# A change to a kernel

A Trainium2 kernel in raw Bass. Each change is traced through the code before it is run; then its result is given, and at the end why.

## The inputs

From the reference program:

~~~python
kernel_name = 'mk_seq_postln_d1_jaxref_r4_c45933'
_drawn_inputs = setup_inputs
def setup_inputs(seed: int=0):
    np.random.seed(seed)
    _w = jnp.asarray
    def _L0_attn_setup():
        import jax, jax.numpy as jnp
        import numpy as np
        K_FACTOR = 0.5
        key = jax.random.key(seed)
        k1, k2, k3, k4 = jax.random.split(key, 4)
        B, S, H, I = (1, 512, 1024, 2752)
        x = jax.random.normal(k1, (B, S, H), dtype=jnp.float32)
        w_gate = jax.random.normal(k2, (I, H), dtype=jnp.float32) * 0.02
        w_up = jax.random.normal(k3, (I, H), dtype=jnp.float32) * 0.02
        w_down = jax.random.normal(k4, (H, I), dtype=jnp.float32) * 0.02
        return {'x': x, 'w_gate': w_gate, 'w_up': w_up, 'w_down': w_down}
    _L0_attn_in = _L0_attn_setup()
    def _L0_ffn_setup():
        import jax, jax.numpy as jnp
        import numpy as np
        LORA_SCALING = 1.0 / 2.0
        def _qlora_linear(x, wq, A, B):
            w = jnp.tile(wq, (1, 4))
            base = x @ w.T
            lora = x @ A.T @ B.T
            return base + lora * LORA_SCALING
        key = jax.random.key(seed)
        ks = jax.random.split(key, 10)
        d, h, r = (1024, 2752, 2)
        return {'x': jax.random.normal(ks[0], (16, 1, d), dtype=jnp.float32), 'w1q': jax.random.normal(ks[1], (h, d // 4), dtype=jnp.float32) * 0.02, 'a1': jax.random.normal(ks[2], (r, d), dtype=jnp.float32) * 0.02, 'b1': jax.random.normal(ks[3], (h, r), dtype=jnp.float32) * 0.02, 'w3q': jax.random.normal(ks[4], (h, d // 4), dtype=jnp.float32) * 0.02, 'a3': jax.random.normal(ks[5], (r, d), dtype=jnp.float32) * 0.02, 'b3': jax.random.normal(ks[6], (h, r), dtype=jnp.float32) * 0.02, 'w2q': jax.random.normal(ks[7], (d, h // 4), dtype=jnp.float32) * 0.02, 'a2': jax.random.normal(ks[8], (r, h), dtype=jnp.float32) * 0.02, 'b2': jax.random.normal(ks[9], (d, r), dtype=jnp.float32) * 0.02}
    _L0_ffn_in = _L0_ffn_setup()
    _d = {'L0_attn_x': _L0_attn_in['x'], 'L0_attn_w_gate': _L0_attn_in['w_gate'], 'L0_attn_w_up': _L0_attn_in['w_up'], 'L0_attn_w_down': _L0_attn_in['w_down'], 'L0_ffn_w1q': _L0_ffn_in['w1q'], 'L0_ffn_a1': _L0_ffn_in['a1'], 'L0_ffn_b1': _L0_ffn_in['b1'], 'L0_ffn_w3q': _L0_ffn_in['w3q'], 'L0_ffn_a3': _L0_ffn_in['a3'], 'L0_ffn_b3': _L0_ffn_in['b3'], 'L0_ffn_w2q': _L0_ffn_in['w2q'], 'L0_ffn_a2': _L0_ffn_in['a2'], 'L0_ffn_b2': _L0_ffn_in['b2']}
    _x0 = _d['L0_attn_x']
    _d['L0_attn_x'] = jax.random.normal(jax.random.fold_in(jax.random.key(seed), 1), (2, 1024, 1024), dtype=_x0.dtype)
    del _x0
    return _d
def setup_inputs(seed=0):
    import zlib
    import numpy as np
    out = dict(_drawn_inputs(seed))
    spreads = {}
    factors = {'L0_ffn_a1': 8.0,
     'L0_ffn_b1': 8.0,
     'L0_ffn_a3': 8.0,
     'L0_ffn_b3': 8.0,
     'L0_ffn_a2': 8.0,
     'L0_ffn_b2': 8.0}
    for name, (base, spread) in spreads.items():
        noise = np.random.default_rng([zlib.crc32(name.encode()), seed]).standard_normal(out[name].shape)
        drawn = base * np.exp(spread * noise) if base else spread * noise
        out[name] = jnp.asarray(drawn.astype(out[name].dtype))
    for name, factor in factors.items():
        out[name] = (out[name] * factor).astype(out[name].dtype)
    return out
~~~

## The kernel

This version passes the check below. Parts that the changes do not touch are left out, as marked.

~~~python
from contextlib import ExitStack
import concourse.bass as bass
from concourse import mybir
F32 = mybir.dt.float32
F32R = mybir.dt.float32r
I8 = mybir.dt.int8
I16 = mybir.dt.int16
I32 = mybir.dt.int32
ALU = mybir.AluOpType
ACT = mybir.ActivationFunctionType
AX = mybir.AxisListType
RMAX = bass.bass_isa.ReduceOp.max
P = 128
TOK, H, I = 2048, 1024, 2752
TB = 512
NB = TOK // TB
NT = TB // P
KH = H // P
CW = 344
# ... lines 20 to 26 left out
EPS = 1e-5
# ... lines 28 to 32 left out
IQ = I // Q4
CQ = -(-IQ // P)
# ... lines 35 to 37 left out
R = 2
LORA = 0.5
STEPS = (CQ - 1) * Q4 + Q4 // 2
IB = (CQ - 1) * Q4 * P + Q4 // 2 * PAIR
LR = 96
# ... lines 43 to 48 left out
def steps_of(c):
    return Q4 if c < CQ - 1 else Q4 // 2
def place(m):
    c = m // Q4
    return c, m - Q4 * c, rows_of(c)
class Steps:
# ... lines 55 to 60 left out
    def done(self):
        self.eng.wait_ge(self.sem, self.base + self.n)
    def done_apart(self, passed):
        self.done()
        self.eng.sem_inc(passed, 1)
# ... lines 66 to 72 left out
def program(nc, xT, xtok, wg, wu, wd, w13, w2, a13, a2, b1, b3, b2, out):
    x1 = nc.dram_tensor("x1", (NB, P, NT, H), F32, kind="Internal").ap()
    with ExitStack() as ctx:
# ... lines 76 to 131 left out
        mv = sb("mv", [P, NT, 2], F32, 4)
        ve = sb("ve", [P, NT], F32, 4)
        mhalf = sb("mhalf", [P, NT], F32, 4)
        rstd = sb("rstd", [P, NT], F32, 4)
        nbias = sb("nbias", [P, NT], F32, 4)
# ... lines 137 to 144 left out
        w2h = put("w2h", [P, CQ, H], F32R)
        b13 = put("b13", [P, IB], F32R)
        b2s = put("b2s", [P, H], F32R)
        a2s = put("a2s", [P, STEPS, 2 * R], F32R)
        a2raw = put("a2raw", [P, STEPS, R], F32)
        a13s = put("a13s", [P, KH, 2 * R], F32)
        keep = put("keep", [P, 2], F32)
        t2s = put("t2s", [P, TB], F32R)
        assert over["at"] <= at["hTh"]
        over["at"] = at["xTh"]
        w2l = put("w2l", [P, CQ, H], F32R)
        w2_in_place = sb("w2_in_place", [P, CQ, H], F32, 4, offset=at["w2l"])
# ... lines 157 to 171 left out
        h2h = put("h2h", [P, 2, TB], F32R)
        h2l = put("h2l", [P, 2, TB], F32R)
# ... lines 174 to 184 left out
        hqh = put("hqh", [P, CQ, TB], F32R)
        hql = put("hql", [P, CQ, TB], F32R)
        assert over["at"] <= at["junkd"]
        banks = [bank(f"bank{i}") for i in range(8)]
# ... lines 189 to 193 left out
        hi_done, lo_done, pe_used = sem("hi_done"), sem("lo_done"), sem("pe_used")
# ... lines 195 to 201 left out
        x_in, ve_ready, rstd_ready, nb_ready, norm_done, x1_out = (
            sem("x_in"), sem("ve_ready"), sem("rstd_ready"), sem("nb_ready"), sem("norm_done"), sem("x1_out"))
# ... lines 204 to 207 left out
        x1t_done, x1t_ready, t1_done, l_ready = sem("x1t_done"), sem("x1t_ready"), sem("t1_done"), sem("l_ready")
        gg_done, uu_done, s_done, h_done, f_done = (
            sem("gg_done"), sem("uu_done"), sem("s_done"), sem("h_done"), sem("f_done"))
        hh_done, hl_done, t2_done, t2_ready = sem("hh_done"), sem("hl_done"), sem("t2_done"), sem("t2_ready")
        qh_done, ql_done, e_done, e_evac, y_in, out_done = (
            sem("qh_done"), sem("ql_done"), sem("e_done"), sem("e_evac"), sem("y_in"), sem("out_done"))
        passed_dve, passed_pool, passed_pe, passed_sp = (
            sem("passed_dve"), sem("passed_pool"), sem("passed_pe"), sem("passed_sp"))
        exact_s = sem("exact_s")
        consts, dve_s, act_s, pool_s = sem("consts"), sem("dve_s"), sem("act_s"), sem("pool_s")
        block = ctx.enter_context(nc.Block())
        LAST_D = USED2 - ND
        def used_base(b, first):
            return 0 if first else USED0 + USEDB * (b - 1)
        def landed(base, i):
            return 4 * base + 16 * (i // 4) + 16
        def free_g(i, b, first):
            return (used_base(b, first) + i - 4 + 1) if (i >= 4 or not first) else None
        def free_d(i, base):
            return base + i - 4 + 1
        def free_u(i, base, first):
            if first or i >= 4:
# ... lines 230 to 232 left out
        def _(sp):
            def load(slot, dst, src, free):
                if free is not None:
                    sp.wait_ge(pe_used, free)
                sp.sem_inc(passed_sp, 1)
                sp.dma_start(dst, src).then_inc(raw_in[slot], 16)
            def load_gu_piece(w, chunk, i, free):
                c, s = i % 4 * 2 * CW, slice(i % 4 * 2 * CW, (i % 4 + 1) * 2 * CW)
                load(i % 4, w_in_place[:, s],
                     w[bass.ds(chunk, 1), :, c:c + 2 * CW].rearrange("o p n -> (o p) n"), free)
            def load_head(b, base, first):
                for i in range(4):
                    for k in (2 * i, 2 * i + 1):
                        if not first:
                            sp.wait_ge(pe_used, base - 4 + i + 1)
                        sp.sem_inc(passed_sp, 1)
# ... lines 249 to 261 left out
            def load_d(base, meanwhile=None):
                def piece(c, d, free, rows=P):
                    s = slice(d % 4 * 512, (d % 4 + 1) * 512)
# ... lines 265 to 267 left out
                if meanwhile is not None:
# ... lines 269 to 276 left out
            def x_tiles(b1, used):
                sp.wait_ge(pe_used, used)
                sp.sem_inc(passed_sp, 1)
                sp.dma_start(y[:, :, :], xtok[bass.ds(b1, 1), :, :, :].rearrange("o p t h -> (o p) t h"))\
# ... lines 281 to 300 left out
            def load_b():
                sp.wait_ge(b_zero, 1)
                for g in range(3):
                    for i, (src, c0) in enumerate(((b1, 0), (b3, 0), (b2, IB), (b2, IB))):
                        r0 = 32 * g + R * (i % 2)
                        sp.dma_start(braw[r0:r0 + R, c0:c0 + src.shape[1]], src).then_inc(b_in, 16)
            def load_xa(b, tiles=range(NT)):
                sp.wait_ge(x1_out, 16 * NT * (b + 1))
                for t in tiles:
                    if t >= 2 or not (isinstance(b, int) and b == 0):
                        sp.wait_ge(x1t_done, NT * b + t - 1)
                    sp.sem_inc(passed_sp, 1)
                    sp.dma_start(xa[:, t % 2, :], x1[bass.ds(b, 1), :, t, :].rearrange("o p h -> (o p) h"))\
                        .then_inc(xa_in[t % 2], 16)
            def load_13(b, chunks):
                base = USED2 + NW13 * b
                for c in chunks:
                    first = isinstance(b, int) and b == 0
                    for i in range(4):
                        w, k = i // 2, i % 2
                        s, m = (c % 2) * 4 + i, steps_of(c) * rows_of(c)
                        if first and c < 2:
                            if c == i == 0:
                                sp.wait_ge(b_ready, 4)
                                sp.wait_ge(pe_used, down_done_with("w13h", "hTh"))
                        else:
                            sp.wait_ge(pe_used, base + 4 * (c - 1))
                        sp.sem_inc(passed_sp, 1)
                        sp.wait_ge(hi_done, base + 4 * (c - 1) + i + 1)
                        sp.sem_inc(passed_sp, 1)
                        sp.dma_start(w13_in_place[:, s, 0:m], w13[c, w, k, :, 0:m])\
                            .then_inc(raw_in[i], 16)
            def load_y(b):
                sp.wait_ge(x1_out, 16 * NT * NB)
                if isinstance(b, int) and b == 0:
                    pass
                else:
                    sp.wait_ge(out_done, 16 * NT * b)
                sp.sem_inc(passed_sp, 1)
# ... lines 340 to 345 left out
            load_13(0, range(2, CQ))
            load_y(0)
            with sp.Fori(1, NB) as b:
                load_13(b, (0,))
                load_xa(b)
                load_13(b, range(1, CQ))
                load_y(b)
            sp.wait_ge(out_done, 16 * NT * NB)
        @block.gpsimd
        def _(pool):
# ... lines 356 to 361 left out
            nc.gpsimd.memset(mhalf[:], -0.5).then_inc(pool_s, 1)
# ... lines 363 to 368 left out
            def low_gu_piece(n, i):
                s = slice((i % 4) * 2 * CW, (i % 4 + 1) * 2 * CW)
# ... lines 371 to 383 left out
            def low_d(base):
                def one(n, d, rows):
                    s = slice((d % 4) * 512, (d % 4 + 1) * 512)
                    low(n, wh[0:rows, s], wl[0:rows, s], w_in_place[0:rows, s])
                for d in range(4):
                    one(base + d, d, rows_in(NC - 1 - d // 2))
                with pool.Fori(1, ND // 4) as g:
                    for d in range(4):
                        one(base + 4 * g + d, d, P)
            def flagged(b):
                pool.wait_ge(bad_ready, b + 1)
                pool.sem_inc(passed_pool, 1)
                nc.gpsimd.partition_all_reduce(flag[:, 0:1], bad[:, 0:1], P, RMAX).then_inc(flag_ready, 1)
            def inv_std(b1):
                pool.wait_ge(ve_ready, b1 + 1)
                nc.gpsimd.tensor_tensor(rstd[:], ve[:], mhalf[:], ALU.pow).then_inc(rstd_ready, 1)
            low_head(0, 0)
            low_gu(0, 4)
            for i in range(8):
                low_gu_piece(NG + i, i)
            for j in range(NJ):
                for t in range(NT):
                    if j < NJ - 2:
                        low_gu_piece(NG + 4 * (j + 2) + t, t)
                    w = w0[:, j, t, :]
                    pool.wait_ge(u0_copied, 4 * j + t + 1)
                    nc.gpsimd.tensor_tensor(w, w, s0[:, j, t, :], ALU.mult).then_inc(w0_ready, 1)
            flagged(0)
            with pool.Fori(1, NB) as b:
# ... lines 413 to 420 left out
                inv_std(b - 1)
                low_gu(base_u, 4)
            for d in range(ND):
                sl = slice((d % 4) * 512, (d % 4 + 1) * 512)
                rows = rows_in(NC - 1 - d // 2)
                low(LAST_D + d, wh[0:rows, sl], wl[0:rows, sl], w_in_place[0:rows, sl])
                if d == 4:
# ... lines 428 to 430 left out
                    nc.gpsimd.affine_select(out=keep[:, 0:1], in_=keep[:, 0:1], compare_op=ALU.is_ge, fill=0.0,
                                            base=R - 1, pattern=[[0, 1]], channel_multiplier=-1).then_inc(keep_ready, 1)
                    nc.gpsimd.affine_select(out=keep[:, 1:2], in_=keep[:, 1:2], compare_op=ALU.is_ge, fill=0.0,
                                            base=-R, pattern=[[0, 1]], channel_multiplier=1).then_inc(keep_ready, 1)
                    nc.gpsimd.memset(t2s[0:LR, :].bitcast(F32), 0.0).then_inc(keep_ready, 1)
                if d == 19:
                    pool.wait_ge(pe_used, down_done_with("braw", "hTl"))
                    nc.gpsimd.memset(braw[0:LR, :], 0.0).then_inc(b_zero, 1)
                if d == 28:
                    pool.wait_ge(pe_used, max(down_done_with("lg", "hTh"), down_done_with("lu", "hTl")))
                    nc.gpsimd.memset(lg[0:LR, :].bitcast(F32), 0.0).then_inc(keep_ready, 1)
                    nc.gpsimd.memset(lu[0:LR, :].bitcast(F32), 0.0).then_inc(keep_ready, 1)
                if d >= ND - NW2:
                    e = d - (ND - NW2)
                    c, sl, rows = e // 2, slice((e % 2) * 512, (e % 2 + 1) * 512), rows_of(e // 2)
                    pool.wait_ge(w2_hi, e + 1)
                    less(w2h[0:rows, c, sl], w2l[0:rows, c, sl], w2_in_place[0:rows, c, sl], w2_lo)
            def low_13(b, c, i):
                s, m = (c % 2) * 4 + i, steps_of(c) * rows_of(c)
                low(USED2 + NW13 * b + 4 * c + i, w13h[:, s, 0:m], w13l[:, s, 0:m], w13_in_place[:, s, 0:m])
            def steps_2(b, last):
                def low_h(m):
                    rows = place(m)[2]
                    pool.wait_ge(hh_done, STEPS * b + m + 1)
                    nc.gpsimd.tensor_tensor(h2l[0:rows, m % 2, :], h2[0:rows, m % 2, :],
                                            h2h[0:rows, m % 2, :].bitcast(F32), ALU.subtract).then_inc(hl_done, 1)
                def low_q(c):
                    rows = rows_of(c)
                    pool.wait_ge(qh_done, CQ * b + c + 1)
                    nc.gpsimd.tensor_tensor(hql[0:rows, c, :], fold[0:rows, :], hqh[0:rows, c, :].bitcast(F32),
                                            ALU.subtract).then_inc(ql_done, 1)
                for m in range(STEPS):
                    c, q, _ = place(m)
                    if c < CQ - 1:
# ... lines 465 to 468 left out
                    if m:
                        low_h(m - 1)
                    if q == 0 and c:
                        low_q(c - 1)
                    if m == 5:
                        inv_std(NB + b - 1)
                low_h(STEPS - 1)
                low_q(CQ - 1)
            for i in range(4):
                low_13(0, 0, i)
            steps_2(0, False)
            with pool.Fori(1, NB - 1) as b:
# ... lines 481 to 486 stand in the diff
            def high(count, slot, hi, piece):
                act.wait_ge(raw_in[slot], count)
                nc.scalar.copy(hi, piece).then_inc(hi_done, 1)
            def high_gu_piece(count, i):
                s = slice((i % 4) * 2 * CW, (i % 4 + 1) * 2 * CW)
                high(count, i % 4, wh[:, s], w_in_place[:, s])
            def high_d(base, d):
                rows = rows_in(NC - 1 - d // 2)
                s = slice((d % 4) * 512, (d % 4 + 1) * 512)
# ... lines 496 to 501 left out
            def evac(b, j, p, base):
                for t in range(NT):
                    if t < NT - 1:
                        act.wait_ge(g_done, 3 * NJ * b + 3 * j + t + 1)
                    else:
                        act.wait_ge(pe_used, base + 4 * j + 4)
                    if isinstance(b, int) and b == 0:
                        dst = s0[:, bass.ds(j, 1), t, :].rearrange("p o n -> p (o n)")
                    else:
                        dst = v[:, t, bass.ds(j * CW, CW)]
                    nc.scalar.activation(dst, banks[4 * p + t][:, 0:CW], ACT.Silu)\
# ... lines 513 to 530 left out
            def search(b, piece, fourth=True):
                for r in range(ROUNDS):
# ... lines 533 to 542 left out
                    act.sem_inc(signs, 1)
                    if fourth:
                        piece()
            def turned(b, j, p):
                for m, c in enumerate(SETS[j]):
                    act.wait_ge(t_done, NC * b + c + 1)
                    if c == YC and not (isinstance(b, int) and b == 0):
                        act.wait_ge(x1_out, 16 * NT * b)
                    rows = rows_in(c)
                    nc.scalar.copy(hTh[0:rows, c, :], banks[4 * p + m][0:rows, :]).then_inc(t_hi, 1)
# ... lines 553 to 566 left out
            def norm(b1, n, dst, sent):
                act.wait_ge(nb_ready, n + 1)
                for t in range(NT):
                    norm_tile(t)
                for t in range(NT):
                    send_tile(n, t, b1, dst, sent)
            def norm_tile(t):
                nc.scalar.activation(y[:, t, :], y[:, t, :], ACT.Identity, scale=rstd[:, t:t + 1],
                                     bias=nbias[:, t:t + 1]).then_inc(norm_done, 1)
            def send_tile(n, t, b1, dst, sent):
                act.wait_ge(norm_done, NT * n + t + 1)
                act.dma_start(dst[bass.ds(b1, 1), :, t, :].rearrange("o p h -> (o p) h"), y[:, t, :])\
                    .then_inc(sent, 16)
# ... lines 580 to 585 left out
            def copy_u(j, t):
                if t < NT - 1:
                    act.wait_ge(u_done, 3 * j + t + 1)
                else:
                    act.wait_ge(pe_used, NG + 4 * j + 4)
                nc.scalar.copy(w0[:, j, t, :], banks[4 * (j % 2) + t][:, 0:CW]).then_inc(u0_copied, 1)
# ... lines 592 to 625 left out
            for d in range(3, ND):
                high_d(last_d, d)
                if d == 29:
                    act.wait_ge(b_in, 16 * 12)
                    nc.scalar.mul(b13[0:LR, :], braw[0:LR, 0:IB], LORA).then_inc(b_ready, 1)
                    nc.scalar.mul(b2s[0:LR, :], braw[0:LR, IB:IB + H], LORA).then_inc(b_ready, 1)
                if d >= ND - NW2 - 2 and d < ND - 2:
# ... lines 633 to 635 left out
                    c, sl, rows = e // 2, slice((e % 2) * 512, (e % 2 + 1) * 512), rows_of(e // 2)
                    act.wait_ge(w2_raw[e], 16)
                    nc.scalar.copy(w2h[0:rows, c, sl], w2_in_place[0:rows, c, sl]).then_inc(w2_hi, 1)
            def high_13(b, c, i):
                s, m = (c % 2) * 4 + i, steps_of(c) * rows_of(c)
                high(4 * (USED2 + NW13 * b) + 16 * (c + 1), i, w13h[:, s, 0:m], w13_in_place[:, s, 0:m])
            def turned_x(b, t):
                act.wait_ge(x1t_done, NT * b + t + 1)
                if not (isinstance(b, int) and b == 0 and t == 0):
                    act.wait_ge(t1_done, NT * b + t)
                    act.wait_ge(l_fold, NT * b + t)
                for i in range(2):
                    nc.scalar.copy(x1T[:, 4 * i:4 * i + 4, :].rearrange("p k t -> p (k t)"), banks[5 + i][:, :])\
                        .then_inc(x1t_ready, 1)
            def steps_2(b, last, before):
                def high_h(m):
                    rows = place(m)[2]
                    act.wait_ge(h_done, STEPS * b + m + 1)
                    if m >= 2:
                        act.wait_ge(t2_done, STEPS * b + m - 1)
                    nc.scalar.copy(h2h[0:rows, m % 2, :], h2[0:rows, m % 2, :]).then_inc(hh_done, 1)
                def high_q(c):
                    rows = rows_of(c)
                    act.wait_ge(f_done, CQ * b + c + 1)
                    nc.scalar.copy(hqh[0:rows, c, :], fold[0:rows, :]).then_inc(qh_done, 1)
                for m in range(STEPS):
                    c, q, rows = place(m)
                    if c < CQ - 1:
# ... lines 664 to 667 left out
                    act.wait_ge(gg_done, STEPS * b + m + 1)
                    if m >= 2:
                        act.wait_ge(h_done, STEPS * b + m - 1)
                    nc.scalar.activation(sg[0:rows, m % 2, :], banks[2 * (m % 2)][0:rows, :], ACT.Silu).then_inc(s_done, 1)
# ... lines 672 to 676 left out
                    if m == 8:
                        act.wait_ge(nb_ready, NB + b)
                    if 0 <= t < NT and m % 2 == 0:
                        norm_tile(t)
                    elif 0 <= t < NT:
                        send_tile(NB + b - 1, t, *before)
                high_h(STEPS - 1)
                high_q(CQ - 1)
            for i in range(4):
                high_13(0, 0, i)
            for t in range(NT):
                turned_x(0, t)
            steps_2(0, False, (NB - 1, x1, x1_out))
            for t in range(NT):
                turned_x(1, t)
            with act.Fori(1, NB - 1) as b:
                steps_2(b, False, (b - 1, out, out_done))
# ... lines 694 to 700 stand in the diff
            es = Steps(dve, exact_s)
            EXACT = 2 + 31 * (5 + NT) + NT + 1 + NT * (1 + 7 * NJ)
            V = nc.vector
            dve.sem_inc(g_freed, 8)
            dve.sem_inc(u_freed, 8)
            dve.wait_ge(consts, 2)
            def step(ins):
                st.mark(ins)
            def take_gate_0():
                with dve.Fori(0, NJ) as j:
                    st.loop(j, NT)
                    for t in range(NT):
                        dve.wait_ge(g_freed, 8 + 4 * j + t + 1)
                        s = s0[:, bass.ds(j, 1), t, :].rearrange("p o n -> p (o n)")
                        step(V.scalar_tensor_tensor(out=v[:, t, bass.ds(j * CW, CW)], in0=s, scalar=-1.0, in1=s,
                                                    op0=ALU.mult, op1=ALU.max, accum_out=mags[:, t, bass.ds(j, 1)]))
                    st.end(NT, NJ)
            def take_gate(b):
                with dve.Fori(0, NJ // 2) as jj:
                    st.loop(jj, 16)
                    for q in range(2):
                        for t in range(NT):
                            dve.wait_ge(g_freed, 8 + 4 * NJ * b + 8 * jj + 4 * q + t + 1)
                            s = v[:, t, bass.ds((2 * jj + q) * CW, CW)]
                            step(V.tensor_scalar(sgn[:, t, bass.ds((2 * jj + q) * CW, CW)], s, 0.0, 2.0,
                                                 ALU.is_ge, ALU.mult))
                            st.done()
                            step(V.scalar_tensor_tensor(out=s, in0=s, scalar=-1.0, in1=s, op0=ALU.mult, op1=ALU.max,
                                                        accum_out=mags[:, t, bass.ds(2 * jj + q, 1)]))
                    st.end(16, NJ // 2)
            def say_probe():
                st.done()
                V.tensor_scalar(negt[:], tc[:, 0, :], -1.0, None, ALU.mult).then_inc(probe, 1)
            def count(b, r):
                say_probe()
                for t in (0, 1):
                    step(V.tensor_scalar(junkd[:, :], v[:, t, :], tc[:, 0, t:t + 1], None, ALU.is_lt, ALU.add,
# ... lines 738 to 740 left out
                step(V.tensor_tensor(sadd[:], ssum[:, :, 0], ssum[:, :, 1], ALU.add))
                st.done()
                step(V.tensor_scalar(sadd[:], sadd[:], -0.5, I / 2 - 0.25, ALU.mult, ALU.add))
                st.done()
                step(V.tensor_scalar(tc[:, 1, 2:4], sadd[:], 12582912.0, -12582912.0, ALU.add, ALU.add))
                st.done()
            def search(b):
                st.done()
                step(V.tensor_reduce(le[:, 0, :], mags[:], AX.X, ALU.add))
                st.done()
                step(V.tensor_scalar(tc[:, 0, :], le[:, 0, :], 0.75 / I, None, ALU.mult))
                step(V.memset(lc[:], 0.0))
                step(V.tensor_scalar(hc[:, 0, :], le[:, 0, :], 2.001 / I, None, ALU.mult))
                step(V.memset(hc[:, 1, :], float(I)))
                for r in range(ROUNDS):
# ... lines 756 to 758 left out
                    step(V.scalar_tensor_tensor(out=qa[:], in0=le[:], scalar=BIG, in1=tc[:], op0=ALU.mult, op1=ALU.max))
                    step(V.scalar_tensor_tensor(out=qb[:], in0=le[:], scalar=BIG, in1=tc[:], op0=ALU.mult, op1=ALU.min))
# ... lines 761 to 767 left out
                    step(V.tensor_scalar(qb[:, 0, :], lc[:, 1, :], -1.0, KEEP_FROM + 4.0, ALU.mult, ALU.add))
# ... lines 769 to 777 left out
                for t in range(NT):
# ... lines 779 to 790 left out
                    step(V.tensor_scalar(junkd[:, :], v[:, t, :], tc[:, 0, t:t + 1], None, ALU.is_lt, ALU.add,
# ... lines 792 to 797 left out
                dve.sem_inc(passed_dve, 1)
# ... lines 799 to 801 left out
                with dve.Else():
                    dve.sem_inc(exact_s, EXACT)
            def exact():
# ... lines 805 to 807 left out
                with dve.Fori(0, 31) as i:
# ... lines 809 to 812 left out
                    for t in range(NT):
                        es.mark(V.tensor_scalar(junkd[:, :], v[:, t, :], le[:, 0, t:t + 1], None, ALU.is_lt, ALU.add,
# ... lines 815 to 818 left out
                    es.mark(V.tensor_tensor(taken[:], taken[:], bit[:], ALU.mult))
# ... lines 820 to 824 left out
                for t in range(NT):
                    es.mark(V.tensor_scalar(junkd[:, :], v[:, t, :], tc[:, 0, t:t + 1], None, ALU.is_lt, ALU.add,
                                            accum_out=tc[:, 1, t:t + 1]))
                    es.done()
                es.mark(V.tensor_scalar(qa[:, 0, :], tc[:, 1, :], -1.0, float(KEEP_FROM), ALU.mult, ALU.add))
                eq, nth = scr[:, 0:CW], scr[:, CW:2 * CW]
                for t in range(NT):
                    es.mark(V.memset(carry[:], 0.0))
                    with dve.Fori(0, NJ) as j:
# ... lines 834 to 838 left out
                        es.mark(V.tensor_tensor_scan(nth, eq, eq, carry[:, 0:1], ALU.add, ALU.max))
                        es.done()
                        es.mark(V.tensor_copy(carry[:], nth[:, CW - 1:CW]))
                        es.mark(V.scalar_tensor_tensor(out=eq, in0=nth, scalar=qa[:, 0, t:t + 1], in1=eq, op0=ALU.is_le,
                                                       op1=ALU.mult))
                        es.done()
                        es.mark(V.tensor_scalar(eq, eq, -1.0, 1.0, ALU.mult, ALU.add))
                        es.done()
                        es.mark(V.tensor_tensor(s, s, eq, ALU.mult))
                        es.done()
                        es.mark(V.scalar_tensor_tensor(out=s, in0=eq, scalar=-1.0, in1=s, op0=ALU.add, op1=ALU.add))
# ... lines 850 to 852 left out
            def take_down(b1, used):
                dve.wait_ge(x_in, 16 * (b1 + 1))
                for n in range(2):
                    for t in range(NT):
                        if t < NT - 1:
                            dve.wait_ge(d_done, 6 * b1 + 3 * n + t + 1)
                        else:
                            dve.wait_ge(pe_used, used + ND - 1 + n)
# ... lines 861 to 873 stand in the diff
                dve.wait_ge(rstd_ready, n + 1)
                V.scalar_tensor_tensor(out=nbias[:], in0=mv[:, :, 0], scalar=-1.0, in1=rstd[:], op0=ALU.mult,
                                       op1=ALU.mult).then_inc(nb_ready, 1)
            def masked(b, j):
                for t in range(NT):
                    s, g = v[:, t, j * CW:(j + 1) * CW], sgn[:, t, j * CW:(j + 1) * CW]
                    st.done()
                    step(V.scalar_tensor_tensor(out=s, in0=s, scalar=tc[:, 0, t:t + 1], in1=s, op0=ALU.is_ge,
                                                op1=ALU.mult))
                    st.done()
                    step(V.scalar_tensor_tensor(out=s, in0=g, scalar=-1.0, in1=s, op0=ALU.add, op1=ALU.mult))
            def take_up(b, used, bias=None):
                masked(b, 0)
                for j in range(NJ):
                    for t in range(NT):
# ... lines 889 to 892 left out
                        else:
                            dve.wait_ge(pe_used, used + 4 * j + 4)
                        V.tensor_tensor(s, banks[4 * (j % 2) + t][:, 0:CW], s, ALU.mult).then_inc(u_freed, 1)
                    if j < NJ - 1:
                        masked(b, j + 1)
                    if j == 1 and bias is not None:
                        norm_bias(bias)
                    turned(b, j)
            def turned(b, j):
                for m, c in enumerate(SETS[j]):
                    rows = rows_in(c)
                    dve.wait_ge(t_hi, NC * b + c + 1)
                    V.tensor_tensor(hTl[0:rows, c, :], banks[4 * (j % 2) + m][0:rows, :],
                                    hTh[0:rows, c, :].bitcast(F32), ALU.subtract).then_inc(t_lo, 1)
            def take_w0():
                for j in range(NJ):
                    for t in range(NT):
                        s = v[:, t, j * CW:(j + 1) * CW]
                        dve.wait_ge(w0_ready, 4 * j + t + 1)
                        V.scalar_tensor_tensor(out=s, in0=s, scalar=tc[:, 0, t:t + 1], in1=w0[:, j, t, :],
                                               op0=ALU.is_ge, op1=ALU.mult).then_inc(u_freed, 1)
# ... lines 914 to 922 left out
            with dve.Fori(1, NB) as b:
# ... lines 924 to 930 left out
                norm_sums(b - 1)
# ... lines 932 to 934 left out
            step(V.tensor_copy(a2s[:, :, 0:R], a2raw[:, :, :]))
            st.done()
            V.tensor_tensor(a2s[:, :, R:2 * R], a2raw[:, :, :], a2s[:, :, 0:R].bitcast(F32), ALU.subtract)\
                .then_inc(a_ready, 1)
            dve.wait_ge(b_ready, 2)
            V.scalar_tensor_tensor(out=b13[64:LR, :], in0=braw[64:LR, 0:IB], scalar=LORA,
                                   in1=b13[64:LR, :].bitcast(F32), op0=ALU.mult, op1=ALU.subtract).then_inc(b_ready, 1)
            V.scalar_tensor_tensor(out=b2s[64:LR, :], in0=braw[64:LR, IB:IB + H], scalar=LORA,
                                   in1=b2s[64:LR, :].bitcast(F32), op0=ALU.mult, op1=ALU.subtract).then_inc(b_ready, 1)
            take_down(NB - 1, LAST_D)
            def fold_x(b, t):
                dve.wait_ge(x1t_ready, 2 * (NT * b + t + 1))
                if t == 0 and not (isinstance(b, int) and b == 0):
                    dve.wait_ge(uu_done, STEPS * b)
# ... lines 949 to 952 left out
                tt = slice(t * P, (t + 1) * P)
                step(V.tensor_copy(xsh[:, :, tt], xf[:]))
                st.done()
                step(V.tensor_tensor(xsl[:, :, tt], xf[:], xsh[:, :, tt].bitcast(F32), ALU.subtract))
            def low_rank_x(b):
                dve.wait_ge(t1_done, NT * (b + 1))
                n = 2 * R
                step(V.tensor_copy(th[0:n, :], banks[7][0:n, :]))
                st.done()
                step(V.tensor_tensor(tl[0:n, :], banks[7][0:n, :], th[0:n, :].bitcast(F32), ALU.subtract))
                st.done()
                for i, dst in enumerate((lg, lu)):
                    for p0, src in ((0, th), (32, tl), (64, th)):
                        step(V.tensor_scalar(dst[p0:p0 + n, :], src[0:n, :].bitcast(F32), keep[0:n, i:i + 1], None,
                                             ALU.mult))
                st.done()
                dve.sem_inc(l_ready, 1)
            def steps_2(b):
                for m in range(STEPS):
                    c, q, rows = place(m)
                    dve.wait_ge(uu_done, STEPS * b + m + 1)
                    dve.wait_ge(s_done, STEPS * b + m + 1)
                    if m >= 2:
                        dve.wait_ge(hl_done, STEPS * b + m - 1)
                    st.done()
                    V.tensor_tensor(h2[0:rows, m % 2, :], banks[2 * (m % 2) + 1][0:rows, :], sg[0:rows, m % 2, :],
                                    ALU.mult).then_inc(h_done, 1)
                    dve.wait_ge(h_done, STEPS * b + m + 1)
                    last = q == steps_of(c) - 1
                    ins = None
                    if q == 1:
                        if c:
                            dve.wait_ge(ql_done, CQ * b + c)
                        ins = V.tensor_tensor(fold[0:rows, :], h2[0:rows, 0, :], h2[0:rows, 1, :], ALU.add)
                    elif q > 1:
                        st.done()
                        ins = V.tensor_tensor(fold[0:rows, :], fold[0:rows, :], h2[0:rows, m % 2, :], ALU.add)
                    if last:
                        ins.then_inc(f_done, 1)
                        dve.wait_ge(f_done, CQ * b + c + 1)
                    elif ins is not None:
                        step(ins)
                    if 1 <= m <= NT:
                        norm_sums(NB + b - 1, [m - 1])
                    if m == 7:
                        norm_bias(NB + b - 1)
            def low_rank_h(b):
                n = 2 * R
                dve.wait_ge(t2_done, STEPS * (b + 1))
                step(V.tensor_copy(t2s[0:n, :], banks[4][0:n, :]))
                step(V.tensor_copy(t2s[64:64 + n, :], banks[4][0:n, :]))
                st.done()
                V.tensor_tensor(t2s[32:32 + n, :], banks[4][0:n, :], t2s[0:n, :].bitcast(F32), ALU.subtract)\
                    .then_inc(t2_ready, 1)
            def take_out(b, t):
                if t == 0:
                    dve.wait_ge(y_in, 16 * (b + 1))
                for n in range(2):
                    dve.wait_ge(e_done, 2 * NT * b + 2 * t + n + 1)
                    s = y[:, t, n * 512:(n + 1) * 512]
                    V.tensor_tensor(s, banks[2 * (t % 2) + n][:, :], s, ALU.add).then_inc(e_evac, 1)
            dve.wait_ge(keep_ready, 5)
            for t in range(NT):
                fold_x(0, t)
            low_rank_x(0)
            def block_2(b):
                steps_2(b)
# ... lines 1020 to 1028 stand in the diff
            with dve.Fori(1, NB - 1) as b:
                st.loop(b - 1, per)
                block_2(b)
                st.end(per, NB - 2)
            steps_2(NB - 1)
# ... lines 1034 to 1042 stand in the diff
            def three(dst, ah, al, bh, bl, start, stop):
                nc.tensor.matmul(dst, ah, bh, start=start, stop=False)
                nc.tensor.matmul(dst, ah, bl, start=False, stop=False)
                return nc.tensor.matmul(dst, al, bh, start=False, stop=stop)
            def chunk(b, base, jj, q, done, first_waits, inside=None, takes_x=False):
                for i in range(4):
                    pe.wait_ge(lo_done, base + 8 * jj + 4 * q + i + 1)
                    if takes_x:
                        pe.wait_ge(x_lo, KH * b + 2 * i + 2)
                    for k in (2 * i, 2 * i + 1):
                        w = slice(k * CW, (k + 1) * CW)
                        for t in range(NT):
                            if k == 0:
                                first_waits(t)
                            tt = slice(t * P, (t + 1) * P)
                            ins = three(banks[4 * q + t][:, 0:CW], xTh[:, k, tt], xTl[:, k, tt], wh[:, w],
# ... lines 1059 to 1061 left out
                    ins.then_inc(pe_used, 1)
                    if i == 2 and inside is not None:
                        inside()
            def turn(b, j, p):
                pe.wait_ge(u_freed, 8 + 4 * NJ * b + 4 * (j + 1))
                pe.sem_inc(passed_pe, 1)
                for m, c in enumerate(SETS[j]):
                    rows = rows_in(c)
                    for t in range(NT):
                        ins = nc.tensor.transpose(banks[4 * p + m][0:rows, t * P:(t + 1) * P],
                                                  v[:, t, c * P:c * P + rows], ident[:, :])
                    ins.then_inc(t_done, 1)
            def turned(b, j):
                pe.wait_ge(t_lo, NC * b + SETS[j][-1] + 1)
                pe.sem_inc(passed_pe, 1)
# ... lines 1077 to 1098 left out
            def down(b1, base, bank_waits):
                for d in range(ND):
# ... lines 1101 to 1103 left out
                    w = slice((d % 4) * 512, (d % 4 + 1) * 512)
                    for t in range(NT):
                        if d < 2 and t >= 2 or d == t == 0:
                            bank_waits(2 * t + n)
                        tt = slice(t * P, (t + 1) * P)
                        ins = three(banks[2 * t + n][:, :], hTh[0:rows, c, tt], hTl[0:rows, c, tt],
# ... lines 1110 to 1112 left out
                    ins.then_inc(pe_used, 1)
            def silu_taken(b, n):
                pe.wait_ge(g_freed, 4 * NJ * (b + 1) + n)
                pe.sem_inc(passed_pe, 1)
# ... lines 1117 to 1128 left out
            with pe.Fori(1, NB) as b:
# ... lines 1130 to 1132 left out
                def y_taken(j, t):
                    bank = 4 * j + t
                    pe.wait_ge(d_evac, 8 * (b - 1) + 4 * (bank % 2) + bank // 2 + 1)
                    pe.sem_inc(passed_pe, 1)
# ... lines 1137 to 1139 left out
            down(NB - 1, used_base(NB, False), lambda bank: None)
            def turn_x(b, t):
                pe.wait_ge(xa_in[t % 2], 16 * (2 * b + t // 2 + 1))
                if not (isinstance(b, int) and b == 0 and t == 0):
                    pe.wait_ge(x1t_ready, 2 * (NT * b + t))
                for k in range(KH):
                    ins = nc.tensor.transpose(banks[5 + k // 4][:, (k % 4) * P:(k % 4 + 1) * P],
                                              xa[:, t % 2, k * P:(k + 1) * P], ident[:, :])
# ... lines 1148 to 1176 stand in the diff
                        if m >= 2:
                            pe.wait_ge((s_done, h_done)[i], STEPS * b + m - 1)
                            pe.sem_inc(passed_pe, 1)
                        for k in range(KQ):
                            s, mm = (c % 2) * 4 + 2 * i + k, slice(q * rows, (q + 1) * rows)
                            three(dst, w13h[:, s, mm], w13l[:, s, mm], xsh[:, k, :], xsl[:, k, :], k == 0, False)
# ... lines 1183 to 1209 stand in the diff
                turn_x(0, t)
                low_rank(0, t)
            pe.wait_ge(b_ready, 4)
            pe.wait_ge(a_ready, 1)
            pe.wait_ge(keep_ready, 5)
            pe.wait_ge(w2_lo, NW2)
            def block_2(b):
# ... lines 1217 to 1224 stand in the diff
            steps_2(NB - 1)
            for t in range(NT):
                down_2(NB - 1, t)
def kernel(L0_attn_x, L0_attn_w_gate, L0_attn_w_up, L0_attn_w_down, L0_ffn_w1q, L0_ffn_a1, L0_ffn_b1, L0_ffn_w3q,
           L0_ffn_a3, L0_ffn_b3, L0_ffn_w2q, L0_ffn_a2, L0_ffn_b2):
    import numpy as np
    import concourse.bacc as bacc
    from concourse.bass_utils import run_bass_kernel_spmd as run
# ... lines 1233 to 1240 left out
    def by_step(a):
        rest = a.shape[1:]
        a = a.reshape(Q4, IQ, *rest)
        out = np.zeros((CQ, Q4, P, *rest), a.dtype)
        out[:CQ - 1] = a[:, :(CQ - 1) * P].reshape(Q4, CQ - 1, P, *rest).swapaxes(0, 1)
        flat = out[CQ - 1].reshape(Q4 * P, *rest)
        for q in range(Q4):
            at = q // 2 * PAIR + q % 2 * HALF
            flat[at:at + LASTQ] = a[q, (CQ - 1) * P:]
        return out.reshape(CQ, Q4 * P, *rest)
    w13 = np.stack([by_step(np.asarray(w).reshape(I, KQ, P)) for w in (L0_ffn_w1q, L0_ffn_w3q)])
    w13 = np.ascontiguousarray(w13.transpose(1, 0, 3, 4, 2))
    def low_b(b):
        return np.ascontiguousarray(by_step(np.asarray(b)).reshape(CQ * Q4 * P, R)[:IB].T)
    a2 = by_step(turned(L0_ffn_a2))
    a2p = np.zeros((P, STEPS, R), a2.dtype)
    for m in range(STEPS):
        c, q, rows = place(m)
        a2p[:rows, m] = a2[c, q * rows:(q + 1) * rows]
    w2 = np.zeros((CQ, P, H), a2.dtype)
    w2t = turned(L0_ffn_w2q)
    w2[:CQ - 1] = w2t[:(CQ - 1) * P].reshape(CQ - 1, P, H)
    for at in (0, HALF):
        w2[CQ - 1, at:at + LASTQ] = w2t[(CQ - 1) * P:]
    a13 = np.concatenate([np.asarray(L0_ffn_a1), np.asarray(L0_ffn_a3)]).reshape(2 * R, KH, P)
# ... lines 1266 to 1275 left out
~~~

## The check

Each version is built for the chip and then run in the instruction-level simulator with its race detector on. The run must end, and the outputs must be finite and agree with the reference within bounds. A version can fail by a data race, a semaphore race, a deadlock, NaN or inf, wrong values, a read of memory that it has not written, or a refusal by the build. The simulator fills memory that was never written with NaN and refuses most reads of bytes that still belong to an earlier tile.

## Change 1, to the kernel above

~~~diff
--- before.py
+++ after.py
@@ -481,6 +481,7 @@
                 steps_2(b, False)
             steps_2(NB - 1, True)
             inv_std(2 * NB - 1)
+            inv_std(2 * NB)
         @block.scalar
         def _(act):
             st = Steps(act, act_s)
@@ -694,7 +695,11 @@
                 for t in range(NT):
                     turned_x(b + 1, t)
             steps_2(NB - 1, True, (NB - 2, out, out_done))
-            norm(NB - 1, 2 * NB - 1, out, out_done)
+            for n, tiles in ((2 * NB - 1, range(NT - 1)), (2 * NB, (NT - 1,))):
+                act.wait_ge(nb_ready, n + 1)
+                for t in tiles:
+                    norm_tile(t)
+                    send_tile(2 * NB - 1, t, NB - 1, out, out_done)
         @block.vector
         def _(dve):
             st = Steps(dve, dve_s)
@@ -861,13 +866,13 @@
                         s = y[:, t, n * 512:(n + 1) * 512]
                         V.tensor_tensor(s, banks[2 * t + n][:, :], s, ALU.add).then_inc(d_evac, 1)
                 dve.wait_ge(d_evac, 8 * (b1 + 1))
-            def norm_sums(n, tiles=range(NT)):
+            def norm_sums(n, tiles=range(NT), ends=(NT - 1,)):
                 for t in tiles:
                     for i in range(2):
                         step(V.bn_stats(stats[:, t, i, :], y[:, t, i * 512:(i + 1) * 512]))
                     st.done_apart(passed_dve)
                     step(V.bn_aggr(mv[:, t, :], stats[:, t, :, :].rearrange("p n s -> p (n s)")))
-                if tiles[-1] == NT - 1:
+                if tiles[-1] in ends:
                     st.done()
                     V.tensor_scalar(ve[:], mv[:, :, 1], EPS, None, ALU.add).then_inc(ve_ready, 1)
             def norm_bias(n):
@@ -1020,9 +1025,10 @@
                 low_rank_h(b)
                 for t in range(NT):
                     fold_x(b + 1, t)
+                    if t == NT - 1:
+                        low_rank_x(b + 1)
                     take_out(b, t)
                 dve.wait_ge(e_evac, 2 * NT * (b + 1))
-                low_rank_x(b + 1)
             n0 = st.n
             block_2(0)
             per = st.n - n0
@@ -1034,9 +1040,11 @@
             low_rank_h(NB - 1)
             for t in range(NT):
                 take_out(NB - 1, t)
-            dve.wait_ge(e_evac, 2 * NT * NB)
-            norm_sums(2 * NB - 1)
-            norm_bias(2 * NB - 1)
+                dve.wait_ge(e_evac, 2 * NT * (NB - 1) + 2 * (t + 1))
+                norm_sums(2 * NB - 1 + t // (NT - 1), [t], [NT - 2, NT - 1])
+                if t == NT - 2:
+                    norm_bias(2 * NB - 1)
+            norm_bias(2 * NB)
         @block.tensor
         def _(pe):
             pe.wait_ge(consts, 2)
@@ -1148,29 +1156,31 @@
                 ins.then_inc(x1t_done, 1)
             def low_rank(b, t):
                 pe.wait_ge(x1t_ready, 2 * (NT * b + t + 1))
-                if t == 0:
-                    pe.sem_inc(passed_pe, 1)
+                pe.sem_inc(passed_pe, 1)
                 for k in range(KH):
                     ins = nc.tensor.matmul(banks[7][0:2 * R, t * P:(t + 1) * P], a13s[:, k, :], x1T[:, k, :],
                                            start=k == 0, stop=k == KH - 1)
                 ins.then_inc(t1_done, 1)
+            def low_h(b, m, frees):
+                c, q, rows = place(m)
+                pe.wait_ge(hl_done, STEPS * b + m + 1)
+                pe.sem_inc(passed_pe, 1)
+                w = a2s[0:rows, m, :]
+                i1 = nc.tensor.matmul(banks[4][0:2 * R, :], w, h2h[0:rows, m % 2, :], start=m == 0, stop=False)
+                if frees:
+                    i1.then_inc(pe_used, 4)
+                nc.tensor.matmul(banks[4][0:2 * R, :], w, h2l[0:rows, m % 2, :], start=False,
+                                 stop=m == STEPS - 1).then_inc(t2_done, 1)
             def steps_2(b):
                 base = USED2 + NW13 * b
                 pe.wait_ge(l_ready, b + 1)
-                def low_h(m, frees):
-                    c, q, rows = place(m)
-                    pe.wait_ge(hl_done, STEPS * b + m + 1)
-                    pe.sem_inc(passed_pe, 1)
-                    w = a2s[0:rows, m, :]
-                    i1 = nc.tensor.matmul(banks[4][0:2 * R, :], w, h2h[0:rows, m % 2, :], start=m == 0, stop=False)
-                    if frees:
-                        i1.then_inc(pe_used, 4)
-                    nc.tensor.matmul(banks[4][0:2 * R, :], w, h2l[0:rows, m % 2, :], start=False,
-                                     stop=m == STEPS - 1).then_inc(t2_done, 1)
                 for m in range(STEPS):
                     c, q, rows = place(m)
                     if q == 0:
                         pe.wait_ge(lo_done, base + 4 * c + 4)
+                        pe.sem_inc(passed_pe, 1)
+                    if m < 2 and not (isinstance(b, int) and b == 0):
+                        pe.wait_ge(e_evac, 2 * NT * b - 2 + 2 * m)
                         pe.sem_inc(passed_pe, 1)
                     for i, (low_x, done) in enumerate(((lg, gg_done), (lu, uu_done))):
                         dst = banks[2 * (m % 2) + i][0:rows, :]
@@ -1183,27 +1193,34 @@
                         mm = slice(c * Q4 * P + q * rows, c * Q4 * P + (q + 1) * rows)
                         nc.tensor.matmul(dst, b13[0:LR, mm], low_x[0:LR, :], start=False, stop=True).then_inc(done, 1)
                     if m >= 2:
-                        low_h(m - 2, q == steps_of(c) - 1)
-                low_h(STEPS - 2, False)
-                low_h(STEPS - 1, False)
-            def down_2(b, t):
+                        low_h(b, m - 2, q == steps_of(c) - 1)
+                low_h(b, STEPS - 2, False)
+            def down_2(b, t, between=None):
                 if t == 0:
-                    pe.wait_ge(ql_done, CQ * (b + 1))
+                    pe.wait_ge(ql_done, CQ * b + CQ - 1)
                     pe.sem_inc(passed_pe, 1)
                 elif t >= 2:
                     pe.wait_ge(e_evac, 2 * NT * b + 2 * (t - 1))
                     pe.sem_inc(passed_pe, 1)
                 tt = slice(t * P, (t + 1) * P)
                 for n in range(2):
-                    dst, w = banks[2 * (t % 2) + n][:, :], slice(n * 512, (n + 1) * 512)
+                    w = slice(n * 512, (n + 1) * 512)
                     for c in range(CQ):
                         rows = rows_of(c)
-                        three(dst, hqh[0:rows, c, tt], hql[0:rows, c, tt], w2h[0:rows, c, w], w2l[0:rows, c, w],
-                              c == 0, False)
-                    if t == 0 and n == 0:
-                        pe.wait_ge(t2_ready, b + 1)
-                        pe.sem_inc(passed_pe, 1)
-                    nc.tensor.matmul(dst, t2s[0:LR, tt], b2s[0:LR, w], start=False, stop=True).then_inc(e_done, 1)
+                        if t == n == 0 and c == CQ - 1:
+                            low_h(b, STEPS - 1, False)
+                            pe.wait_ge(ql_done, CQ * (b + 1))
+                            pe.sem_inc(passed_pe, 1)
+                        three(banks[2 * (t % 2) + n][:, :], hqh[0:rows, c, tt], hql[0:rows, c, tt], w2h[0:rows, c, w],
+                              w2l[0:rows, c, w], c == 0, False)
+                    if n == 0 and between is not None:
+                        between()
+                if t == 0:
+                    pe.wait_ge(t2_ready, b + 1)
+                    pe.sem_inc(passed_pe, 1)
+                for n in range(2):
+                    nc.tensor.matmul(banks[2 * (t % 2) + n][:, :], t2s[0:LR, tt], b2s[0:LR, n * 512:(n + 1) * 512],
+                                     start=False, stop=True).then_inc(e_done, 1)
             pe.wait_ge(small_in, 16 * 2)
             pe.wait_ge(d_evac, 8 * NB)
             for t in range(NT):
@@ -1217,8 +1234,7 @@
                 steps_2(b)
                 for t in range(NT):
                     turn_x(b + 1, t)
-                    down_2(b, t)
-                    low_rank(b + 1, t)
+                    down_2(b, t, lambda: low_rank(b + 1, t))
             block_2(0)
             with pe.Fori(1, NB - 1) as b:
                 block_2(b)
~~~

### Trace

1. Hunks, in order.
 - Pool: one more `inv_std(2 * NB)`, touching `ve`, `rstd`, `ve_ready`, `rstd_ready`.
 - ACT tail: `norm` becomes two rounds (tiles 0..2, then 3), touching `rstd`, `nbias`, `y`, `nb_ready`, `norm_done`, `out_done`.
 - `norm_sums`: gains `ends`, touching `mv`, `ve`, `ve_ready`.
 - DVE `block_2`: `low_rank_x` moves before the last `take_out`, touching bank 7, `lg`, `lu`, `l_ready`, `e_evac`.
 - DVE tail: per-tile sums and two `norm_bias`.
 - PE: `low_rank` always bumps `passed_pe`; `low_h` is hoisted; `steps_2` waits on `e_evac` for m<2.
 - `down_2`: an earlier `ql_done` count, `low_h(STEPS-1)` inside, `between`, and the LoRA matmuls last. Banks 0..4 and 7.
 - `block_2` on PE passes the lambda.
 - Constants: NB=4, NT=4, CQ=6 (688/128 rounded up), STEPS=22.

2. PE `steps_2`, banks 0..3. `l_ready` used to follow the full `e_evac` wait; now it does not. Is bank 0 overwritten before it is evacuated? For b=1, m=0 waits `e_evac` >= 8-2 = 6: tiles 0, 1, 2 are evacuated, and tile 2 is the last user of banks 0 and 1. m=1 waits 8: tile 3, banks 2 and 3. For b=3 the counts are 22 and 24. Block 0 has no earlier `down_2`. The removed ordering is restored by these two waits.

3. `down_2` at t=0 now waits `ql_done` 6b+5. Chunks 0..4 of `hql` are covered, and each follows its `hqh` copy. Are banks 0 and 1 free of step m=20? `low_h(b, 20)` already waited `hl_done` 22b+21, which follows `hh_done` and `h_done` for m=20; the DVE multiply there waited `s_done`, so both banks have been read. Banks 2 and 3 (m=21) are written at t=1, after `low_h(b, 21)` waited `hl_done` 22b+22. Chunk 5 is read after `ql_done` 6(b+1). Covered.

4. Accumulation groups. Banks 0 and 1 stay open together until the LoRA matmuls, and bank 4 and bank 7 matmuls run while bank 0 is open. The Trainium skill's PSUM page says that a first matmul clears bits over its own 2 KiB bank and written quadrants only, so separate banks do not disturb one another. Every dst keeps one `c == 0` start and one final stop. Operands and shapes are the old ones.

5. Deadlock, b=0 middle. PE: `turn_x(1,0)`, `down_2(0,0)` through chunk 4, then `low_h(0,21)` waits `hl_done` 22. Pool reaches it from `hh_done` 22, on ACT, from `h_done` 22: none needs a later PE instruction. `between` then waits `x1t_ready` 2*(4+1)=10; ACT `turned_x(1,0)` needs `x1t_done` 5 (already issued), `t1_done` 4 and `l_fold` 4, from the block before. Then `t2_ready` 1 needs `t2_done` 22, issued before it.
 DVE then runs `fold_x(1,0)`, `take_out(0,0)` and so on. At t=3 it waits `t1_done` 8 in `low_rank_x`; PE reaches `low_rank(1,3)` after `e_evac` 4, which `take_out(0,1)` already supplied. `take_out(0,3)` follows, with `e_done` 8. No cycle appears.

6. Moved `low_rank_x`: bank 7 is read after `t1_done` 8 and rewritten by PE only after the next `l_ready`. `lg` and `lu` were last read in `steps_2(b)`, whose `uu_done` `fold_x` waits on. `per` is measured on `block_2(0)`, with the same marks in a new order. The lambda is called at once, so its b and t are current. `t2s` is rewritten a block later, after DVE has taken every `e_done`. These close.

7. DVE tail, t=2: `e_evac` >= 24+6 = 30, then sums of tile 2 and `ve[:]` from all four `mv` columns. Column 3 holds the previous block's values, written and finite. `ve_ready` becomes 8. Pool's `inv_std(7)` writes `rstd`, DVE `norm_bias(7)` waits `rstd_ready` 8 and raises `nb_ready` to 8. The second `ve[:]` write at t=3 follows that `rstd_ready` wait, so Pool's first read of `ve` is finished. Counts 9 for `inv_std(8)`, `norm_bias(8)` and ACT's second round agree.

8. Now the reuse of `rstd` and `nbias`. Each is a single [P, NT] tensor. ACT's first round, after `nb_ready` 8, issues for t=0,1,2 `scale=rstd[:, t:t + 1], bias=nbias[:, t:t + 1]`, each with `.then_inc(norm_done, 1)`. Pool's second call is `pool.wait_ge(ve_ready, b1 + 1)` and then `tensor_tensor(rstd[:], ...)`: all four columns, so columns 0..2 are rewritten. What makes Pool wait until ACT has read them?
 `ve_ready` 9 comes from DVE after `take_out(3,3)` and the sums of tile 3. DVE waits there on `e_done` 31 and 32 (PE), `e_evac` 32 (itself) and `st`. PE's tile 3 waits `e_evac` 28 (DVE). `norm_done` is awaited in `send_tile` on ACT alone; `out_done` is awaited at the end by SP only. No ACT increment made after `nb_ready` 8 reaches Pool or DVE.

9. The same holds for `nbias`: `norm_bias(8)` waits only `rstd_ready` 9 and writes `nbias[:]`, columns 0..2 included. Could earlier blocks' form show a hidden order? In blocks 0..3, the next writes came after DVE waited `s_done` increments issued on ACT behind the norm tiles; the tail has none. `norm_bias` is printed in full, and so are `inv_std` and `norm_tile`.

10. Severity. The rewritten columns 0..2 receive the same numbers, since `mv[:, 0:3]` is unchanged, and PE's tile 3 matmuls probably take longer than three activations; values would stay right. The accesses nevertheless are a write and reads of the same bytes on different engines, with no semaphore path between them, as the architecture page of the Trainium skill says engines synchronise only through semaphores.

11. Weighing: the PE reordering holds by counts and no deadlock or NaN source appears. The unordered pair in the tail, Pool's second `rstd[:]` write (and DVE's second `nbias[:]` write) against ACT's reads for tiles 0..2, exists on every schedule as a missing order. The forecast is that the race detector reports it, with values otherwise correct.

Verdict before the run: it fails with a data race (chance of passing: 13 in 100).

### Result

The version failed with a data race.

~~~text
RaceCondition: Single-core race (core 0)
WRITE(rstd_89) without proper synchronization with prior op READ(rstd_89) which is Activation instruction #1207, but this WRITE is only synchronized with Activation instructions through #1206.
Prior Instruction I-4906 : ACT Activation wait:S[nb_ready]>=8 out=[dt.float32@y_64_set:[[4096, 128], [1, 1024]]] in=[dt.float32@y_64_set:[[4096, 128], [1, 1024]], dt.float32@nbias_90_set:[[4, 128], [1, 1]], dt.float32@rstd_89_set:[[4, 128], [1, 1]], 0] func=ActivationFunctionType.Identity  update:S[norm_done]++1
Current Instruction I-2320 :  PL TensorTensor wait:S[ve_ready]>=9 out=[dt.float32@rstd_89_set:[[4, 128], [1, 4]]] in=[dt.float32@ve_87_set:[[4, 128], [1, 4]], dt.float32@mhalf_88_set:[[4, 128], [1, 4]]] op=AluOpType.pow  update:S[rstd_ready]++1
~~~

## Trying a fix

Step 8 found this: Pool's write of rstd_89, waiting ve_ready>=9, is unordered after ACT's read, instruction #1207 at nb_ready>=8. Step 9's nbias write has the same gap. Pool must await norm_done 4*7+3 = 31; norm_bias(2 * NB) inherits it through rstd_ready 9.

~~~diff
--- before.py
+++ after.py
@@ -482,4 +482,5 @@
             steps_2(NB - 1, True)
             inv_std(2 * NB - 1)
+            pool.wait_ge(norm_done, NT * 2 * NB - 1)
             inv_std(2 * NB)
         @block.scalar
~~~

Earlier blocks leave norm_done at 28, and tiles 0..2 of ACT's first round raise it to 31, so the wait covers all three reads of rstd and nbias. That round needs only nb_ready 8, which Pool's previous call feeds, so no cycle arises. The 32nd increment follows nb_ready 9 and thus the wait. The remaining risk is a second fault in the PE reordering or in left-out lines, which the counts make unlikely. Chance of passing: 89 in 100.

The patched version passed the check.

The run confirms that one Pool wait for `norm_done` 31 clears the reported race; it was not run on a chip. The patch cures the fault and orders `nbias` too. It gives up overlap of Pool's last `inv_std` with ACT's first round. "Pool must await norm_done" is too strong: a DVE wait before the tile 3 `norm_sums` would also order both writes. No run tested the reordered PE hunks alone.

## Why change 1 failed

The deciding rule comes from the architecture page of the Trainium skill: engines synchronise only through semaphores, so a rewrite on another engine needs a path from the earlier read. Before the change the tail had one `inv_std(2 * NB - 1)` and one `norm_bias`, with no later writer.

On a chip the rewritten columns 0 to 2 would receive identical values; harm is therefore unlikely, and this is not run.

The trace in hindsight. The forecast was right. Step 8 decided it, by asking what makes Pool wait for ACT's reads and finding `norm_done` awaited on ACT alone. Recounted, the counts of steps 7 and 8 hold: `e_evac` 30 at t=2, `e_done` 31 and 32, PE's `e_evac` 28, and `ve_ready` 9. The message confirms the `rstd` pair; it does not name the `nbias` pair of step 9, which the patched version also orders, through `rstd_ready`. The patched version keeps the PE reordering, so its pass supports steps 2 to 6 under the simulator. Step 5 rests on left-out lines for `l_fold`; step 9 rests on left-out lines for where ACT's norm tiles fall among the steps. In step 10 the duration of the tile 3 matmuls is a guess.

To carry over. When one pass over a single-buffered per-column tensor is split into rounds, check that each later round writes only its own columns, or is ordered, by its own wait or through a chain of waits, after an increment that the earlier round's reader makes once it has read.
